# First version of the whole DLRM tower: folded third-order interaction by block-diagonal matmuls, gathers, three-layer top network, hand-placed semaphores over five engines

A Trainium2 kernel in raw Bass, reviewed for correctness before it was run.

## The reference

~~~python
import numpy as np
import jax
import jax.numpy as jnp
def _softmax(x, axis=-1):
    return jax.nn.softmax(x, axis=axis)
def _gelu(x):
    return jax.nn.gelu(x, approximate=True)
def _silu(x):
    return jax.nn.silu(x)
def _sigmoid(x):
    return jax.nn.sigmoid(x)
def _layernorm(x, axis=-1, eps=1e-05):
    m = jnp.mean(x, axis=axis, keepdims=True)
    v = jnp.var(x, axis=axis, keepdims=True)
    return (x - m) / jnp.sqrt(v + eps)
def _scatter_add(tgt, idx, src, axis=0):
    return tgt.at[idx].add(src)
def _segment_sum(src, seg, n):
    return jax.ops.segment_sum(src, seg, n)
kernel_name = 'mk_dlrm_tower_d1_rec_r8_c4f279'
def setup_inputs(seed: int=0):
    np.random.seed(seed)
    _w = jnp.asarray
    def _rec_inputs():
        import jax
        import jax.numpy as jnp
        _tk = jax.random.key(seed)
        dense_ctx = jax.random.normal(jax.random.fold_in(_tk, 190), (1024, 16), jnp.float32)
        ids = jnp.stack([jax.random.randint(jax.random.fold_in(_tk, 200 + f), (1024,), 0, v, jnp.int32) for f, v in enumerate([1000, 12500, 1250, 1000, 125000, 1250, 1000, 1250, 1000, 1250, 12500, 1000, 1250, 12500, 125000, 12500, 12500, 12500, 12500, 1250, 125000, 1250, 1000, 12500, 1000, 1000])], axis=1)
        tbl_0 = 0.05 * jax.random.normal(jax.random.fold_in(_tk, 500 + 0), (1000, 32), jnp.float32)
        tbl_1 = 0.05 * jax.random.normal(jax.random.fold_in(_tk, 500 + 1), (12500, 32), jnp.float32)
        tbl_2 = 0.05 * jax.random.normal(jax.random.fold_in(_tk, 500 + 2), (1250, 32), jnp.float32)
        tbl_3 = 0.05 * jax.random.normal(jax.random.fold_in(_tk, 500 + 3), (1000, 32), jnp.float32)
        tbl_4 = 0.05 * jax.random.normal(jax.random.fold_in(_tk, 500 + 4), (125000, 32), jnp.float32)
        tbl_5 = 0.05 * jax.random.normal(jax.random.fold_in(_tk, 500 + 5), (1250, 32), jnp.float32)
        tbl_6 = 0.05 * jax.random.normal(jax.random.fold_in(_tk, 500 + 6), (1000, 32), jnp.float32)
        tbl_7 = 0.05 * jax.random.normal(jax.random.fold_in(_tk, 500 + 7), (1250, 32), jnp.float32)
        tbl_8 = 0.05 * jax.random.normal(jax.random.fold_in(_tk, 500 + 8), (1000, 32), jnp.float32)
        tbl_9 = 0.05 * jax.random.normal(jax.random.fold_in(_tk, 500 + 9), (1250, 32), jnp.float32)
        tbl_10 = 0.05 * jax.random.normal(jax.random.fold_in(_tk, 500 + 10), (12500, 32), jnp.float32)
        tbl_11 = 0.05 * jax.random.normal(jax.random.fold_in(_tk, 500 + 11), (1000, 32), jnp.float32)
        tbl_12 = 0.05 * jax.random.normal(jax.random.fold_in(_tk, 500 + 12), (1250, 32), jnp.float32)
        tbl_13 = 0.05 * jax.random.normal(jax.random.fold_in(_tk, 500 + 13), (12500, 32), jnp.float32)
        tbl_14 = 0.05 * jax.random.normal(jax.random.fold_in(_tk, 500 + 14), (125000, 32), jnp.float32)
        tbl_15 = 0.05 * jax.random.normal(jax.random.fold_in(_tk, 500 + 15), (12500, 32), jnp.float32)
        tbl_16 = 0.05 * jax.random.normal(jax.random.fold_in(_tk, 500 + 16), (12500, 32), jnp.float32)
        tbl_17 = 0.05 * jax.random.normal(jax.random.fold_in(_tk, 500 + 17), (12500, 32), jnp.float32)
        tbl_18 = 0.05 * jax.random.normal(jax.random.fold_in(_tk, 500 + 18), (12500, 32), jnp.float32)
        tbl_19 = 0.05 * jax.random.normal(jax.random.fold_in(_tk, 500 + 19), (1250, 32), jnp.float32)
        tbl_20 = 0.05 * jax.random.normal(jax.random.fold_in(_tk, 500 + 20), (125000, 32), jnp.float32)
        tbl_21 = 0.05 * jax.random.normal(jax.random.fold_in(_tk, 500 + 21), (1250, 32), jnp.float32)
        tbl_22 = 0.05 * jax.random.normal(jax.random.fold_in(_tk, 500 + 22), (1000, 32), jnp.float32)
        tbl_23 = 0.05 * jax.random.normal(jax.random.fold_in(_tk, 500 + 23), (12500, 32), jnp.float32)
        tbl_24 = 0.05 * jax.random.normal(jax.random.fold_in(_tk, 500 + 24), (1000, 32), jnp.float32)
        tbl_25 = 0.05 * jax.random.normal(jax.random.fold_in(_tk, 500 + 25), (1000, 32), jnp.float32)
        _rk = jax.random.fold_in(_tk, 7)
        W_top1 = 0.0606339 * jax.random.normal(jax.random.fold_in(_tk, 801), (272, 512), jnp.float32)
        W_top2 = 0.0441942 * jax.random.normal(jax.random.fold_in(_tk, 802), (512, 256), jnp.float32)
        W_top3 = 0.0625 * jax.random.normal(jax.random.fold_in(_tk, 803), (256, 1), jnp.float32)
        b_top1 = jnp.zeros((512,), jnp.float32)
        b_top2 = jnp.zeros((256,), jnp.float32)
        return (dense_ctx, ids, tbl_0, tbl_1, tbl_2, tbl_3, tbl_4, tbl_5, tbl_6, tbl_7, tbl_8, tbl_9, tbl_10, tbl_11, tbl_12, tbl_13, tbl_14, tbl_15, tbl_16, tbl_17, tbl_18, tbl_19, tbl_20, tbl_21, tbl_22, tbl_23, tbl_24, tbl_25, W_top1, b_top1, W_top2, b_top2, W_top3)
    dense_ctx, ids, tbl_0, tbl_1, tbl_2, tbl_3, tbl_4, tbl_5, tbl_6, tbl_7, tbl_8, tbl_9, tbl_10, tbl_11, tbl_12, tbl_13, tbl_14, tbl_15, tbl_16, tbl_17, tbl_18, tbl_19, tbl_20, tbl_21, tbl_22, tbl_23, tbl_24, tbl_25, W_top1, b_top1, W_top2, b_top2, W_top3 = _rec_inputs()
    def _L0_rec_setup():
        import jax, jax.numpy as jnp
        import numpy as np
        M_FIELDS = 26
        H1 = 128
        H2 = 128
        BATCH = 256
        EMB_K = 32
        def _cin_layer(x_prev, x0, W, b):
            return jnp.einsum('bik,bjk,hij->bhk', x_prev, x0, W) + b[None, :, None]
        key = jax.random.key(seed)
        k0, k1, k2, k3, k4 = jax.random.split(key, 5)
        inputs = jax.random.normal(k0, (BATCH, M_FIELDS, EMB_K), dtype=jnp.float32)
        W1 = jax.random.normal(k1, (H1, M_FIELDS, M_FIELDS), dtype=jnp.float32) * 0.05
        b1 = jax.random.normal(k2, (H1,), dtype=jnp.float32) * 0.05
        W2 = jax.random.normal(k3, (H2, H1, M_FIELDS), dtype=jnp.float32) * 0.05
        b2 = jax.random.normal(k4, (H2,), dtype=jnp.float32) * 0.05
        return {'inputs': inputs, 'W1': W1, 'b1': b1, 'W2': W2, 'b2': b2}
    _L0_rec_all = _L0_rec_setup()
    _L0_rec_in = {k: v for k, v in _L0_rec_all.items() if k in ('W1', 'b1', 'W2', 'b2')}
    del _L0_rec_all
    return {'dense_ctx': dense_ctx, 'ids': ids, 'tbl_0': tbl_0, 'tbl_1': tbl_1, 'tbl_2': tbl_2, 'tbl_3': tbl_3, 'tbl_4': tbl_4, 'tbl_5': tbl_5, 'tbl_6': tbl_6, 'tbl_7': tbl_7, 'tbl_8': tbl_8, 'tbl_9': tbl_9, 'tbl_10': tbl_10, 'tbl_11': tbl_11, 'tbl_12': tbl_12, 'tbl_13': tbl_13, 'tbl_14': tbl_14, 'tbl_15': tbl_15, 'tbl_16': tbl_16, 'tbl_17': tbl_17, 'tbl_18': tbl_18, 'tbl_19': tbl_19, 'tbl_20': tbl_20, 'tbl_21': tbl_21, 'tbl_22': tbl_22, 'tbl_23': tbl_23, 'tbl_24': tbl_24, 'tbl_25': tbl_25, 'W_top1': W_top1, 'b_top1': b_top1, 'W_top2': W_top2, 'b_top2': b_top2, 'W_top3': W_top3, 'L0_rec_W1': _L0_rec_in['W1'], 'L0_rec_b1': _L0_rec_in['b1'], 'L0_rec_W2': _L0_rec_in['W2'], 'L0_rec_b2': _L0_rec_in['b2']}
def reference(dense_ctx, ids, tbl_0, tbl_1, tbl_2, tbl_3, tbl_4, tbl_5, tbl_6, tbl_7, tbl_8, tbl_9, tbl_10, tbl_11, tbl_12, tbl_13, tbl_14, tbl_15, tbl_16, tbl_17, tbl_18, tbl_19, tbl_20, tbl_21, tbl_22, tbl_23, tbl_24, tbl_25, W_top1, b_top1, W_top2, b_top2, W_top3, L0_rec_W1, L0_rec_b1, L0_rec_W2, L0_rec_b2):
    import jax
    import jax.numpy as jnp
    def _L0_rec_ref(inputs, W1, b1, W2, b2):
        import jax, jax.numpy as jnp
        import numpy as np
        M_FIELDS = 26
        H1 = 128
        H2 = 128
        BATCH = 256
        EMB_K = 32
        def _cin_layer(x_prev, x0, W, b):
            return jnp.einsum('bik,bjk,hij->bhk', x_prev, x0, W) + b[None, :, None]
        x1 = _cin_layer(inputs, inputs, W1, b1)
        x2 = _cin_layer(x1, inputs, W2, b2)
        res = jnp.concatenate([x1, x2], axis=1)
        return jnp.sum(res, axis=-1)
    e = jnp.stack([tbl_0[ids[:, 0]], tbl_1[ids[:, 1]], tbl_2[ids[:, 2]], tbl_3[ids[:, 3]], tbl_4[ids[:, 4]], tbl_5[ids[:, 5]], tbl_6[ids[:, 6]], tbl_7[ids[:, 7]], tbl_8[ids[:, 8]], tbl_9[ids[:, 9]], tbl_10[ids[:, 10]], tbl_11[ids[:, 11]], tbl_12[ids[:, 12]], tbl_13[ids[:, 13]], tbl_14[ids[:, 14]], tbl_15[ids[:, 15]], tbl_16[ids[:, 16]], tbl_17[ids[:, 17]], tbl_18[ids[:, 18]], tbl_19[ids[:, 19]], tbl_20[ids[:, 20]], tbl_21[ids[:, 21]], tbl_22[ids[:, 22]], tbl_23[ids[:, 23]], tbl_24[ids[:, 24]], tbl_25[ids[:, 25]]], axis=1)
    z = _L0_rec_ref(e, L0_rec_W1, L0_rec_b1, L0_rec_W2, L0_rec_b2)
    z = z.reshape(z.shape[0], -1)
    h = jnp.concatenate([z, dense_ctx], axis=1)
    h = jnp.maximum(h @ W_top1 + b_top1, 0.0)
    h = jnp.maximum(h @ W_top2 + b_top2, 0.0)
    y = h @ W_top3
    return y
_drawn_inputs = setup_inputs
def setup_inputs(seed=0):
    import zlib
    import numpy as np
    out = dict(_drawn_inputs(seed))
    spreads = {'b_top1': (0.0, 2.0), 'b_top2': (0.0, 0.8)}
    factors = {'tbl_0': 8.0,
     'tbl_1': 8.0,
     'tbl_2': 8.0,
     'tbl_3': 8.0,
     'tbl_4': 8.0,
     'tbl_5': 8.0,
     'tbl_6': 8.0,
     'tbl_7': 8.0,
     'tbl_8': 8.0,
     'tbl_9': 8.0,
     'tbl_10': 8.0,
     'tbl_11': 8.0,
     'tbl_12': 8.0,
     'tbl_13': 8.0,
     'tbl_14': 8.0,
     'tbl_15': 8.0,
     'tbl_16': 8.0,
     'tbl_17': 8.0,
     'tbl_18': 8.0,
     'tbl_19': 8.0,
     'tbl_20': 8.0,
     'tbl_21': 7.892,
     'tbl_22': 8.0,
     'tbl_23': 8.0,
     'tbl_24': 8.0,
     'tbl_25': 8.0,
     'L0_rec_W1': 7.81,
     'L0_rec_W2': 4.086,
     'dense_ctx': 5.608}
    for name, (base, spread) in spreads.items():
        noise = np.random.default_rng([zlib.crc32(name.encode()), seed]).standard_normal(out[name].shape)
        drawn = base * np.exp(spread * noise) if base else spread * noise
        out[name] = jnp.asarray(drawn.astype(out[name].dtype))
    for name, factor in factors.items():
        out[name] = (out[name] * factor).astype(out[name].dtype)
    return out
~~~

## The kernel

A first version; none has passed the check yet.

The kernel folds both CIN layers into one symmetric cubic form. It precomputes `M = W2·W1s`, folds it onto sorted triples l ≤ b ≤ c, and then needs only the sum over k of x_l·x_b·x_c for each batch row. VectorE builds the pair products `P` and a block-diagonal `BD`, TensorE contracts them four rows at a time, and ScalarE scatters the results into `CS0`/`CS12`, which feed the `TW` matmuls and the top MLP. Gathers, products, contraction and the previous block's MLP overlap across four blocks of 256 rows, ordered by counted semaphores.

~~~python
from contextlib import ExitStack
import concourse.bass as bass
from concourse import mybir
F32 = mybir.dt.float32
I32 = mybir.dt.int32
U32 = mybir.dt.uint32
ALU = mybir.AluOpType
ACT = mybir.ActivationFunctionType
AX_X = mybir.AxisListType.X
B = 1024
F = 26
K = 32
H = 128
DC = 16
N1 = 512
N2 = 256
TILE = 128
Q = TILE // K
NB = K
HALF = NB // 2
QUAD = 4
BLOCK = 2 * TILE
NBLK = B // BLOCK
QUADS_HALF = HALF // QUAD
QUADS_TILE = NB // QUAD
QUADS_BLK = 2 * QUADS_TILE
GROUPS = [(11, 26), (5, 11), (0, 5)]
LS = [hi for _, hi in GROUPS]
PN = [sum(F - b for b in range(lo, hi)) for lo, hi in GROUPS]
PW = max(PN)
SLOT0 = [sum(n + 1 for n in LS[:g]) for g in range(3)]
SLOTS = sum(n + 1 for n in LS)
SUBSLOT = [0, 0, LS[1] + 1]
SUBS = LS[1] + 1 + LS[2] + 1
GROUP_OF = [next(g for g, (lo, hi) in enumerate(GROUPS) if lo <= b < hi) for b in range(F)]
COL = [sum(F - x for x in range(GROUPS[GROUP_OF[b]][0], b)) for b in range(F)]
L1 = F + 1
CUT = 13
MA = CUT * F
MB = MA + (F - CUT) * (F - CUT)
MW = MB + 1
def at(i, j):
    return F * i + j if i < CUT else MA + (F - CUT) * (i - CUT) + (j - CUT)
def tower_kernel(nc, dense, ids, tables, wt1, bt1, wt2, bt2, wt3, cw1, cb1, cw2, cb2, out):
    with ExitStack() as ctx:
        def sb(name, shape, dt=F32):
            return ctx.enter_context(nc.sbuf_tensor(name, shape, dt))
        def bank(name):
            return ctx.enter_context(nc.psum_tensor(name, [128, 512], F32))
        def sem(name):
            return ctx.enter_context(nc.semaphore(name))
        P_N = HALF * 3 * PW
        CS0_N = L1 * BLOCK
        CS12_N = SUBS * BLOCK
        M_N = F * MW
        TC_N = SLOTS * PW
        W2T_N = F * H
        arena = sb("arena", [128, max(2 * P_N + CS0_N + CS12_N, M_N + TC_N + W2T_N)])
        P = arena[:, 0:2 * P_N].rearrange("p (r i c) -> p r i c", r=2, i=HALF)
        CS0 = arena[:, 2 * P_N:2 * P_N + CS0_N].rearrange("p (l b) -> p l b", b=BLOCK)
        CS12 = arena[:, 2 * P_N + CS0_N:2 * P_N + CS0_N + CS12_N].rearrange("p (l b) -> p l b", b=BLOCK)
        M = arena[:, 0:M_N].rearrange("p (l c) -> p l c", c=MW)
        Tc = arena[:, M_N:M_N + TC_N].rearrange("p (s c) -> p s c", c=PW)
        W2nat = arena[:, M_N:M_N + H * F].rearrange("p (i l) -> p i l", l=F)
        W2T = arena[:, M_N + TC_N:M_N + TC_N + W2T_N].rearrange("p (l h) -> p l h", h=H)
        E = sb("E", [128, 2, F, K])
        XT = sb("XT", [128, 2, F, NB])
        BD = sb("BD", [128, 2, NB, Q, L1])
        S = sb("S", [128, 2, F])
        TW = sb("TW", [PW, SLOTS, H])
        VT = sb("VT", [F, H])
        W1raw = sb("W1raw", [128, F, F])
        W1s = sb("W1s", [128, MW])
        ident = sb("ident", [128, 128])
        ids_all = sb("ids_all", [128, B // TILE, F], I32)
        ids_now = sb("ids_now", [128, 2, F], I32)
        rows = sb("rows", [10, 128])
        cols = sb("cols", [128, 10])
        kb = sb("kb", [128, 2])
        densN = sb("densN", [128, B // TILE, DC])
        densT = sb("densT", [DC, B])
        A1 = sb("A1", [128, 2, N1])
        A1d = sb("A1d", [DC, N1])
        A2 = sb("A2", [128, N1 // 128, N2])
        ST = sb("ST", [F, BLOCK])
        ZT = sb("ZT", [128, 2, BLOCK])
        H1T = sb("H1T", [128, N1 // 128, BLOCK])
        H2T = sb("H2T", [128, N2 // 128, BLOCK])
        Y = sb("Y", [1, B])
        pC0 = [bank("pC0a"), bank("pC0b")]
        pC12 = [bank("pC12a"), bank("pC12b")]
        pZ = bank("pZ")
        pH = [bank("pHa"), bank("pHb")]
        pG = bank("pG")
        C0v = [p[0:PN[0], 0:QUAD * Q * L1].rearrange("p (i q l) -> p i q l", q=Q, l=L1) for p in pC0]
        C12v = [p[0:PW, 0:QUAD * Q * SUBS].rearrange("p (i q l) -> p i q l", q=Q, l=SUBS) for p in pC12]
        ids_loaded = sem("ids_loaded")
        w1_loaded = sem("w1_loaded")
        w2_loaded = sem("w2_loaded")
        rows_loaded = sem("rows_loaded")
        dense_loaded = sem("dense_loaded")
        top_loaded = sem("top_loaded")
        ident_zero = sem("ident_zero")
        ident_ready = sem("ident_ready")
        ids_staged = sem("ids_staged")
        gathers_begun = sem("gathers_begun")
        gathered = [sem("gathered_even"), sem("gathered_odd")]
        zeroed = sem("zeroed")
        w1_step = sem("w1_step")
        pre_psum = sem("pre_psum")
        pre_out = sem("pre_out")
        folded = sem("folded")
        slot0_copied = sem("slot0_copied")
        e_used = sem("e_used")
        xt_ready = sem("xt_ready")
        bd_ready = sem("bd_ready")
        s_ready = sem("s_ready")
        p_ready = sem("p_ready")
        c0_done = sem("c0_done")
        c12_done = sem("c12_done")
        c0_out = sem("c0_out")
        c12_out = sem("c12_out")
        st_psum = sem("st_psum")
        st_out = sem("st_out")
        z_psum = sem("z_psum")
        z_out = sem("z_out")
        h1_psum = sem("h1_psum")
        h1_out = sem("h1_out")
        h2_psum = sem("h2_psum")
        h2_out = sem("h2_out")
        y_psum = sem("y_psum")
        y_out = sem("y_out")
        stored = sem("stored")
        PB = [pC0[0], pC0[1], pC12[0], pC12[1], pZ, pH[0], pH[1], pG]
        four = lambda n: [list(range(x, min(x + 4, n))) for x in range(0, n, 4)]
        prep = [("cols", [0])]
        prep += [("w2t", g) for g in four(F)]
        prep += [("m", [l]) for l in range(F)]
        prep += [("dense", g) for g in four(B // TILE)]
        N_M = sum(kind in ("cols", "w2t", "m") for kind, _ in prep)
        prep += [("tw", g) for g in four(SLOTS)] + [("vt", [0])]
        N_PREP = len(prep)
        W2T_OUT = 1 + len(four(F))
        def group_of_slot(s):
            return 0 if s < SLOT0[1] else 1 if s < SLOT0[2] else 2
        block = ctx.enter_context(nc.Block())
        @block.sync
        def _(sp):
            sp.dma_start(ids_all[:], ids.rearrange("(t p) f -> p t f", p=TILE)).then_inc(ids_loaded, 16)
            sp.dma_start(W2nat, cw2).then_inc(w2_loaded, 16)
            sp.dma_start(W1raw[:], cw1).then_inc(w1_loaded, 16)
            sp.dma_start(rows[0:4, :], bt1.rearrange("(a b) -> a b", b=128)).then_inc(rows_loaded, 16)
            sp.dma_start(rows[4:6, :], bt2.rearrange("(a b) -> a b", b=128)).then_inc(rows_loaded, 16)
            sp.dma_start(rows[6:8, :], wt3.rearrange("(a b) o -> a (b o)", b=128)).then_inc(rows_loaded, 16)
            sp.dma_start(rows[8:9, :], cb1.rearrange("(a b) -> a b", a=1)).then_inc(rows_loaded, 16)
            sp.dma_start(rows[9:10, :], cb2.rearrange("(a b) -> a b", a=1)).then_inc(rows_loaded, 16)
            sp.dma_start(densN[:], dense.rearrange("(t p) f -> p t f", p=TILE)).then_inc(dense_loaded, 16)
            sp.dma_start(A1[:], wt1[0:2 * H, :].rearrange("(c p) n -> p c n", p=128)).then_inc(top_loaded, 16)
            sp.dma_start(A1d[:], wt1[2 * H:2 * H + DC, :]).then_inc(top_loaded, 16)
            sp.dma_start(A2[:], wt2.rearrange("(c p) n -> p c n", p=128)).then_inc(top_loaded, 16)
            sp.wait_ge(y_out, NBLK)
            sp.dma_start(out.rearrange("b o -> o b"), Y[:]).then_inc(stored, 16)
            sp.wait_ge(stored, 16)
        @block.gpsimd
        def _(pool):
            nc.gpsimd.memset(ident[:], 0.0).then_inc(ident_zero, 1)
            pool.wait_ge(ident_zero, 1)
            nc.gpsimd.affine_select(out=ident[:], in_=ident[:], compare_op=ALU.not_equal, fill=1.0, base=0,
                                    pattern=[[-1, 128]], channel_multiplier=1).then_inc(ident_ready, 1)
            pool.wait_ge(ids_loaded, 16)
            def tile(n, s, first):
                if not first:
                    pool.wait_ge(gathered[s], 16 * F * n)
                nc.gpsimd.tensor_copy(ids_now[:, s, :],
                                      ids_all[:, bass.ds(2 * n + s, 1), :].rearrange("p o f -> p (o f)")
                                      ).then_inc(ids_staged, 1)
                pool.wait_ge(ids_staged, 2 * n + s + 1)
                if not first:
                    pool.wait_ge(e_used, 2 * n + s - 1)
                pool.sem_inc(gathers_begun, 1)
                for f in range(F):
                    nc.gpsimd.indirect_dma_start(
                        out=E[:, s, f, :], out_offset=None, in_=tables[f],
                        in_offset=bass.IndirectOffsetOnAxis(ap=ids_now[:, s, f:f + 1].bitcast(U32), axis=0),
                    ).then_inc(gathered[s], 16)
            for s in range(2):
                tile(0, s, True)
            with pool.Fori(1, NBLK) as n:
                for s in range(2):
                    tile(n, s, False)
        @block.vector
        def _(dve):
            nc.vector.memset(BD[:], 0.0).then_inc(zeroed, 1)
            dve.wait_ge(zeroed, 1)
            for s in range(2):
                for q in range(Q):
                    nc.vector.memset(BD[K * q:K * q + K, s, :, q, 0], 1.0).then_inc(zeroed, 1)
            dve.wait_ge(w1_loaded, 16)
            w1t = W1raw[:].rearrange("p i j -> p j i")
            nc.vector.tensor_tensor(W1s[:, 0:MA].rearrange("p (i j) -> p i j", j=F), W1raw[:, 0:CUT, :],
                                    w1t[:, 0:CUT, :], ALU.add).then_inc(w1_step, 1)
            nc.vector.tensor_tensor(W1s[:, MA:MB].rearrange("p (i j) -> p i j", j=F - CUT), W1raw[:, CUT:F, CUT:F],
                                    w1t[:, CUT:F, CUT:F], ALU.add).then_inc(w1_step, 1)
            dve.wait_ge(w1_step, 2)
            flat = W1raw[:].rearrange("p i j -> p (i j)")
            nc.vector.tensor_copy(W1s[:, 0:MA:F + 1], flat[:, 0:MA:F + 1]).then_inc(w1_step, 1)
            nc.vector.tensor_copy(W1s[:, MA:MB:F - CUT + 1], flat[:, at(0, 0) + (F + 1) * CUT::F + 1]).then_inc(w1_step, 1)
            dve.wait_ge(pre_out, 1)
            nc.vector.tensor_copy(W1s[:, MB:MW], cols[:, 8:9]).then_inc(w1_step, 1)
            nc.vector.tensor_scalar(kb[:], cols[:, 8:10], float(K), None, ALU.mult).then_inc(w1_step, 1)
            dve.wait_ge(pre_out, W2T_OUT)
            nc.vector.memset(Tc, 0.0).then_inc(zeroed, 1)
            dve.wait_ge(zeroed, 2 + 2 * Q)
            dve.wait_ge(w1_step, 6)
            for b in range(F):
                g = GROUP_OF[b]
                nc.vector.tensor_copy(Tc[:, SLOT0[g], COL[b]:COL[b] + F - b], W1s[:, at(b, b):at(b, b) + F - b])
            dve.wait_ge(pre_out, N_M)
            def parts(n):
                return [(x, y) for x, y in ((0, min(n, CUT)), (CUT, n)) if x < y]
            def m_rows(l, a0, a1, c0, c1):
                step = F if a0 < CUT else F - CUT
                return bass.AP(tensor=M.tensor, offset=M.offset + l * MW + at(a0, c0),
                               ap=[list(M.ap[0]), [step, a1 - a0], [1, c1 - c0]])
            def m_cols(c0, c1, a0, a1, b):
                step = F if a0 < CUT else F - CUT
                return bass.AP(tensor=M.tensor, offset=M.offset + c0 * MW + at(a0, b),
                               ap=[list(M.ap[0]), [step, a1 - a0], [MW, c1 - c0]])
            for b in range(F):
                s0, x = SLOT0[GROUP_OF[b]] + 1, COL[b]
                for a0, a1 in parts(b):
                    nc.vector.tensor_tensor(Tc[:, s0 + a0:s0 + a1, x:x + F - b], M[:, a0:a1, at(b, b):at(b, b) + F - b],
                                            m_rows(b, a0, a1, b, F), ALU.add)
                last = nc.vector.tensor_copy(Tc[:, s0 + b, x:x + F - b], M[:, b, at(b, b):at(b, b) + F - b])
            last.then_inc(folded, 1)
            dve.wait_ge(folded, 1)
            for b in range(F - 1):
                s0, x = SLOT0[GROUP_OF[b]] + 1, COL[b]
                for a0, a1 in parts(b + 1):
                    t = Tc[:, s0 + a0:s0 + a1, x + 1:x + F - b]
                    last = nc.vector.tensor_tensor(t, t, m_cols(b + 1, F, a0, a1, b), ALU.add)
            last.then_inc(folded, 1)
            dve.wait_ge(folded, 2)
            dve.wait_ge(pre_psum, N_PREP)
            nc.vector.memset(P[:, :, :, PW + PN[1]:2 * PW], 0.0).then_inc(zeroed, 1)
            def tile(n, s, first):
                dve.wait_ge(gathered[s], 16 * F * (n + 1))
                nc.vector.transpose(XT[:, s].rearrange("p f i -> p (f i)"),
                                    E[:, s].rearrange("p f k -> p (f k)")).then_inc(xt_ready, 1)
                if not first:
                    dve.wait_ge(st_psum, n)
                nc.vector.tensor_reduce(S[:, s, :], E[:, s], AX_X, ALU.add).then_inc(e_used, 1)
                dve.wait_ge(xt_ready, 2 * n + s + 1)
                if not first:
                    dve.wait_ge(c12_done, QUADS_TILE * (2 * n + s - 1))
                for q in range(Q):
                    r = slice(K * q, K * q + K)
                    last = nc.vector.tensor_copy(BD[r, s, :, q, 1:L1], XT[r, s].rearrange("p f i -> p i f"))
                last.then_inc(bd_ready, 1)
                for half in range(2):
                    if not (first and s == 0):
                        dve.wait_ge(c12_done, QUADS_HALF * (4 * n + 2 * s + half - 1))
                    i0 = HALF * half
                    for b in range(F):
                        x = PW * GROUP_OF[b] + COL[b]
                        last = nc.vector.tensor_tensor(
                            P[:, half, :, x:x + F - b],
                            XT[:, s, b:F, i0:i0 + HALF].rearrange("p c i -> p i c"),
                            XT[:, s, b, i0:i0 + HALF].unsqueeze(2).broadcast_to([128, HALF, F - b]), ALU.mult)
                    last.then_inc(p_ready, 1)
            for s in range(2):
                tile(0, s, True)
            with dve.Fori(1, NBLK) as n:
                for s in range(2):
                    tile(n, s, False)
        @block.scalar
        def _(act):
            for i, (kind, g) in enumerate(prep):
                src = PB[i % len(PB)]
                if kind == "cols":
                    dst, view = cols[:], src[:, 0:10]
                elif kind == "w2t":
                    dst, view = W2T[:, g[0]:g[-1] + 1, :], src[:, 0:len(g) * H].rearrange("p (l h) -> p l h", h=H)
                elif kind == "m":
                    dst, view = M[:, g[0], :], src[:, 0:MW]
                elif kind == "dense":
                    dst, view = densT[:, g[0] * TILE:(g[-1] + 1) * TILE], src[0:DC, 0:len(g) * TILE]
                elif kind == "tw":
                    dst, view = TW[:, g[0]:g[-1] + 1, :], src[0:PW, 0:len(g) * H].rearrange("p (s h) -> p s h", h=H)
                else:
                    dst, view = VT[:], src[0:F, 0:H]
                act.wait_ge(pre_psum, i + 1)
                nc.scalar.copy(dst, view).then_inc(pre_out, 1)
            def quad(n, s, j):
                v = QUADS_BLK * n + QUADS_TILE * s + j
                i0 = TILE * s + QUAD * j
                act.wait_ge(c0_done, v + 1)
                for i in range(QUAD):
                    last = nc.scalar.copy(CS0[0:PN[0], :, i0 + i:i0 + i + TILE - K + 1:K].rearrange("p l q -> p q l"),
                                          C0v[j % 2][:, i])
                last.then_inc(c0_out, 1)
                act.wait_ge(c12_done, v + 1)
                for i in range(QUAD):
                    last = nc.scalar.copy(CS12[0:PW, :, i0 + i:i0 + i + TILE - K + 1:K].rearrange("p l q -> p q l"),
                                          C12v[j % 2][:, i])
                last.then_inc(c12_out, 1)
            def mlp1(n):
                for c in range(2):
                    act.wait_ge(h1_psum, 2 * n + c + 1)
                    for d in range(2):
                        last = nc.scalar.activation(H1T[:, 2 * c + d, :], pH[c][:, BLOCK * d:BLOCK * (d + 1)], ACT.Relu,
                                                    bias=cols[:, 2 * c + d:2 * c + d + 1])
                    last.then_inc(h1_out, 1)
            def mlp2(n):
                act.wait_ge(h2_psum, n + 1)
                for d in range(2):
                    last = nc.scalar.activation(H2T[:, d, :], pG[:, BLOCK * d:BLOCK * (d + 1)], ACT.Relu,
                                                bias=cols[:, 4 + d:5 + d])
                last.then_inc(h2_out, 1)
            def mlp3(n):
                act.wait_ge(y_psum, n + 1)
                nc.scalar.copy(Y[:, bass.ds(n * BLOCK, BLOCK)], pH[0][0:1, 0:BLOCK]).then_inc(y_out, 1)
            def row_sums(n):
                act.wait_ge(st_psum, n + 1)
                nc.scalar.copy(ST[:], pG[0:F, 0:BLOCK]).then_inc(st_out, 1)
            def z_rows(n):
                act.wait_ge(z_psum, n + 1)
                for d in range(2):
                    last = nc.scalar.activation(ZT[:, d, :], pZ[:, BLOCK * d:BLOCK * (d + 1)], ACT.Identity,
                                                bias=kb[:, d:d + 1])
                last.then_inc(z_out, 1)
            def blk(n, first):
                for j in range(QUADS_TILE):
                    quad(n, 0, j)
                if not first:
                    mlp1(n - 1)
                for j in range(QUADS_TILE):
                    quad(n, 1, j)
                    if j == QUADS_HALF:
                        row_sums(n)
                if not first:
                    mlp2(n - 1)
                z_rows(n)
                if not first:
                    mlp3(n - 1)
            act.wait_ge(w1_step, 6)
            blk(0, True)
            with act.Fori(1, NBLK) as n:
                blk(n, False)
            mlp1(NBLK - 1)
            mlp2(NBLK - 1)
            mlp3(NBLK - 1)
        @block.tensor
        def _(pe):
            pe.wait_ge(ident_ready, 1)
            for i, (kind, g) in enumerate(prep):
                dst = PB[i % len(PB)]
                if i >= len(PB):
                    pe.wait_ge(pre_out, i - len(PB) + 1)
                if kind == "cols":
                    pe.wait_ge(rows_loaded, 16 * 5)
                    last = nc.tensor.transpose(dst[:, 0:10], rows[:], ident[0:10, 0:10])
                elif kind == "w2t":
                    pe.wait_ge(w2_loaded, 16)
                    for x, l in enumerate(g):
                        last = nc.tensor.transpose(dst[:, x * H:(x + 1) * H], W2nat[:, :, l], ident[:])
                elif kind == "m":
                    if g[0] == 0:
                        pe.wait_ge(w1_step, 5)
                        pe.wait_ge(pre_out, W2T_OUT)
                    last = nc.tensor.matmul(dst[:, 0:MW], W2T[:, g[0], :], W1s[:], start=True, stop=True)
                elif kind == "dense":
                    pe.wait_ge(dense_loaded, 16)
                    for x, t in enumerate(g):
                        last = nc.tensor.transpose(dst[0:DC, x * TILE:(x + 1) * TILE], densN[:, t, :], ident[:])
                elif kind == "tw":
                    pe.wait_ge(folded, 2)
                    for x, s in enumerate(g):
                        last = nc.tensor.transpose(dst[0:PW, x * H:(x + 1) * H], Tc[:, s, :], ident[:])
                else:
                    last = nc.tensor.transpose(dst[0:F, 0:H], M[:, :, MB], ident[:])
                last.then_inc(pre_psum, 1)
            pe.wait_ge(pre_out, N_PREP)
            def tile(n, s, first):
                pe.wait_ge(bd_ready, 2 * n + s + 1)
                for j in range(QUADS_TILE):
                    half = j // QUADS_HALF
                    v = QUADS_BLK * n + QUADS_TILE * s + j
                    if s == 1 and j == QUADS_HALF:
                        row_sums(n)
                    if j % QUADS_HALF == 0:
                        pe.wait_ge(p_ready, 4 * n + 2 * s + half + 1)
                    for g in range(3):
                        if g < 2 and not (first and s == 0 and j < 2):
                            pe.wait_ge([c0_out, c12_out][g], v - 1)
                        for i in range(QUAD):
                            step = QUAD * j + i
                            view = C0v[j % 2][:, i] if g == 0 else \
                                C12v[j % 2][:, i, :, SUBSLOT[g]:SUBSLOT[g] + LS[g] + 1]
                            last = nc.tensor.matmul(view, P[:, half, step % HALF, PW * g:PW * (g + 1)],
                                                    BD[:, s, step, :, 0:LS[g] + 1], start=True, stop=True)
                        if g == 0:
                            last.then_inc(c0_done, 1)
                    last.then_inc(c12_done, 1)
            def row_sums(n):
                pe.wait_ge(e_used, 2 * n + 2)
                for s in range(2):
                    last = nc.tensor.transpose(pG[0:F, s * TILE:(s + 1) * TILE], S[:, s, :], ident[:])
                last.then_inc(st_psum, 1)
            def z_rows(n):
                pe.wait_ge(c0_out, QUADS_BLK * (n + 1))
                pe.wait_ge(c12_out, QUADS_BLK * (n + 1))
                pe.wait_ge(st_out, n + 1)
                moving = [(slot, CS0, slot) for slot in range(SLOT0[1])]
                moving += [(slot, CS12, slot - SLOT0[1]) for slot in range(SLOT0[1], SLOTS)]
                z1 = [m for m in moving if m[0] in SLOT0]
                z2 = [m for m in moving if m[0] not in SLOT0]
                for x, (slot, cs, l) in enumerate(z1):
                    r = PN[group_of_slot(slot)]
                    nc.tensor.matmul(pZ[:, 0:BLOCK], TW[0:r, slot, :], cs[0:r, l, :], start=(x == 0),
                                     stop=(x == len(z1) - 1))
                for x, (slot, cs, l) in enumerate(z2):
                    r = PN[group_of_slot(slot)]
                    nc.tensor.matmul(pZ[:, BLOCK:2 * BLOCK], TW[0:r, slot, :], cs[0:r, l, :], start=(x == 0), stop=False)
                nc.tensor.matmul(pZ[:, BLOCK:2 * BLOCK], VT[:], ST[:], start=False, stop=True).then_inc(z_psum, 1)
            def mlp1(n, dense_cols):
                pe.wait_ge(z_out, n + 1)
                for c in range(N1 // 128):
                    o = pH[c // 2][:, BLOCK * (c % 2):BLOCK * (c % 2 + 1)]
                    w = slice(128 * c, 128 * (c + 1))
                    nc.tensor.matmul(o, A1[:, 0, w], ZT[:, 0, :], start=True, stop=False)
                    nc.tensor.matmul(o, A1[:, 1, w], ZT[:, 1, :], start=False, stop=False)
                    last = nc.tensor.matmul(o, A1d[:, w], dense_cols, start=False, stop=True)
                    if c % 2:
                        last.then_inc(h1_psum, 1)
            def mlp2(n):
                pe.wait_ge(h1_out, 2 * n + 2)
                for d in range(N2 // 128):
                    for c in range(N1 // 128):
                        last = nc.tensor.matmul(pG[:, BLOCK * d:BLOCK * (d + 1)], A2[:, c, 128 * d:128 * (d + 1)],
                                                H1T[:, c, :], start=(c == 0), stop=(c == N1 // 128 - 1))
                last.then_inc(h2_psum, 1)
            def mlp3(n):
                pe.wait_ge(h2_out, n + 1)
                for d in range(N2 // 128):
                    last = nc.tensor.matmul(pH[0][0:1, 0:BLOCK], cols[:, 6 + d:7 + d], H2T[:, d, :],
                                            start=(d == 0), stop=(d == N2 // 128 - 1))
                last.then_inc(y_psum, 1)
            def blk(n, first):
                tile(n, 0, first)
                if not first:
                    mlp1(n - 1, densT[:, bass.ds((n - 1) * BLOCK, BLOCK)])
                tile(n, 1, first)
                if not first:
                    mlp2(n - 1)
                z_rows(n)
                if not first:
                    mlp3(n - 1)
            pe.wait_ge(top_loaded, 16 * 3)
            blk(0, True)
            with pe.Fori(1, NBLK) as n:
                blk(n, False)
            pe.wait_ge(y_out, NBLK - 1)
            mlp1(NBLK - 1, densT[:, (NBLK - 1) * BLOCK:B])
            mlp2(NBLK - 1)
            mlp3(NBLK - 1)
_TABLES = [f"tbl_{f}" for f in range(26)]
_OTHERS = ["dense_ctx", "ids", "W_top1", "b_top1", "W_top2", "b_top2", "W_top3",
           "L0_rec_W1", "L0_rec_b1", "L0_rec_W2", "L0_rec_b2"]
def kernel(**inputs):
    import numpy as _np
    import concourse.bacc as _bacc
    from concourse import mybir as _mybir
    from concourse.bass_utils import run_bass_kernel_spmd as _run
    nc = _bacc.Bacc("TRN2", target_bir_lowering=False, num_devices=1)
    arrays, aps = {}, {}
    for name in _TABLES + _OTHERS:
        a = _np.ascontiguousarray(inputs[name])
        arrays[f"in_{name}"] = a
        aps[name] = nc.dram_tensor(f"in_{name}", a.shape, _mybir.dt.from_np(a.dtype), kind="ExternalInput").ap()
    y = nc.dram_tensor("out_y", (1024, 1), _mybir.dt.float32, kind="ExternalOutput").ap()
    o = {n: aps[n] for n in _OTHERS}
    tower_kernel(nc, o["dense_ctx"], o["ids"], [aps[t] for t in _TABLES], o["W_top1"], o["b_top1"], o["W_top2"],
                 o["b_top2"], o["W_top3"], o["L0_rec_W1"], o["L0_rec_b1"], o["L0_rec_W2"], o["L0_rec_b2"], y)
    r = _run(nc, [arrays], core_ids=[0])
    return r.results[0]["out_y"]
~~~

## The check

The check is the build for the chip, then a run in the instruction-level simulator with its race detector on. The run must end, and the outputs must be finite and agree with the reference within bounds. The ways it can end:

A. it passes
B. a data race: two accesses to the same memory (SBUF, PSUM or DRAM) that nothing orders, a PSUM bank conflict among them
C. a semaphore race: a wait that different increments can meet, or an increment or clear that is not ordered with a wait and can change what the wait sees
D. deadlock or hang: instructions wait on each other for ever, whether the build finds the cycle, the simulator stops, or the run times out
E. NaN or inf turns up in an output or on the way
F. wrong values: finite, but they differ from the reference by more than the check allows
G. a read of memory that was never written or still holds another tile's data, or an access out of bounds
H. the build refuses the kernel: no space, an operand or instruction that the hardware rules do not allow, or a check of the builder such as low-precision accumulation
I. the chip stops the program with an error

## The review, before the run

**Space.** The arena is max(23040, 21936) floats. All SBUF tensors come to about 191.9 kB per partition, below the roughly 208 KiB usable. The eight PSUM tensors fill the eight banks, and the widest quad view is 4·4·27 = 432 of 512 columns.

**Arena overlay.** `P` covers [0, 11520) over `M`. DVE writes it only after `dve.wait_ge(folded, 2)` and `dve.wait_ge(pre_psum, N_PREP)`, with N_PREP = 49. `CS0` and `CS12` lie over the tail of `M`, `Tc` and `W2T`. ACT writes them after `c0_done`, which follows PE's last prep read and DVE's fold. `Tc` replaces `W2nat` after `pre_out` ≥ 8, when all seven `w2t` copies are out. Safe.

**Prep counts.** `zeroed` is 1+8+1 = 10 against `2 + 2 * Q`. `w1_step` reaches 6, and PE needs 5. Bank i%8 is reused after `pre_out` ≥ i−7. `tw` waits for `folded` 2, which needs N_M = 34 copies, all issued earlier. No cycle.

**Gathers.** `gathered[s]` gains 416 per trip. Batch n+1 on a slot is issued only after 416(n+1) has arrived, so DVE's wait can be met only by complete batches. `e_used` ≥ 2n+s−1 frees the slot's previous tile. The transpose that also reads `E` precedes the reduce on the same in-order engine.

**P, BD, XT, S.** With t = 2n+s, `BD[:, s]` waits for `c12_done` ≥ 8(t−1), which covers tile t−2. A `P` half with index h waits for 4(h−1), which covers h−2. `XT` is read back after `xt_ready`, and its overwrite is covered through the previous tile's `c12_done` waits. `S` waits for `st_psum` ≥ n.

**Quad banks.** `c0_out` and `c12_out` ≥ v−1 free the bank used at v−2. Eight quads per tile keeps parity across tiles.

**Least-trusted place: `pG` and `pH[0]`, reused without a direct wait.**
- `mlp2(n-1)` overwrites `pG` after `row_sums(n)` but does not wait on `st_out`. At j=7 PE has waited for `c12_out` ≥ 16n+14, the increment of ACT's quad j=5. ACT issues that after its `row_sums(n)` copy, so the order holds.
- `mlp1(n-1)` overwrites `pH[0]` after `mlp3(n-2)`. In `tile(n,0)` at j=2 PE waits for `c0_out` ≥ 16n+1, which ACT reaches after its `mlp3(n-2)` copy. After the loop the explicit `pe.wait_ge(y_out, NBLK - 1)` does the same.
- `pZ` is covered by `z_out`. `ZT`, `H1T`, `H2T`, `ST` and `CS*` are covered by ACT's earlier waits on `h1_psum`, `h2_psum`, `y_psum` and `z_psum`.

**Accumulation groups.** Each group in a shared bank (`pZ`, `pH`, `pG`) finishes before the next `start=True`. The Trainium skill's PSUM page says such a start clears written-bits and not data, so finished halves survive.

**Algebra.** For sorted triples the fold gives M[l,(b,c)], plus M[b,(l,c)] if l<b, plus M[c,(l,b)] if b<c, which handles equal indices correctly. `at`, `m_rows` and `m_cols` use step 26 below CUT and 13 above. The diagonal slices have 13 elements each. The slot 0 columns give z1, `VT`·`ST` carries b1 into z2, and `kb` adds 32·b. The 32×32 VectorE transpose maps (q,i),(f,k) to (q,k),(f,i), and the `CS` columns i0+i+32q match the batch order.

**Uninitialised reads.** Group 1 has 111 of 120 products, and `P[..., 231:240]` is zeroed. `Tc` is zeroed before filling. `M` has all 508 columns. All ten `rows` are loaded under one total of 80.

**Deadlock.** PE and ACT visit quads, mlp1, row sums, mlp2, z and mlp3 in compatible orders. In its tiles, DVE waits on PE only for earlier tiles. SP's wait for `y_out` = 4 is reached.

**Build.** Operands start at partitions 0/32/64/96, and free patterns stay within four dimensions. Residual risk is in builder calls that the code alone cannot confirm: register-valued waits in `Fori`, `sem_inc`, and the positional `tensor_reduce` arguments. Unused `slot0_copied` and `s_ready` are harmless, since `folded` and `e_used` cover those hazards.

**Numerics.** Everything is fp32, with sums of moderate terms.

Chances: A 64%, B 9%, C 4%, D 3%, E 1%, F 4%, G 3%, H 11%, I 1%.

Forecast: A

## The result

The version passed the check.

## Why

The pass is the only run shown, and no run with a part left out is shown. It settles that the kernel builds, ends, raises no race report and agrees within the bounds. Which line is necessary is read from the code, and every slip below is not run.

**Tail of the top network.** `mlp3(n)` writes `pH[0][0:1, 0:BLOCK]`, a bank that `mlp1(n + 1)` writes again.
- Inside the loop, `tile(n, 0, first)` orders this. At j=2, v is 16n+2, so PE waits for `c0_out` ≥ 16n+1. ACT gives that increment after its `mlp3(n - 2)` copy at the end of block n−1.
- After the loop no further tile follows. ACT runs `z_rows(3)` before `mlp3(2)`, so `z_out` ≥ 4 does not cover that copy.
- `pe.wait_ge(y_out, NBLK - 1)` supplies the order. Without it, PE's `mlp1(3)` could write `pH[0]` while ACT copies `Y` out of it.

**`pG`, shared by row sums and second layer.** PE's `mlp2(n - 1)` has no wait on `st_out`. At j=7 of the second tile, v−1 is 16n+14. ACT reaches that `c12_out` count at its quad j=5, after `if j == QUADS_HALF: row_sums(n)`. Moving ACT's row sums behind its last quad would remove this cover.

**Quad banks.** `pe.wait_ge([c0_out, c12_out][g], v - 1)` means quads up to v−2 have been copied, and v−2 used the same bank. A wait for `v - 2` would let PE write the bank that ACT still reads. Group 2 needs no wait because it shares the `pC12` bank with group 1.

**`P` and `BD`.** With half index h = 4n+2s+half, DVE waits for `c12_done` ≥ 4(h−1), which finishes half h−2, the last user of that slot. `BD` waits for 8(t−1), which finishes tile t−2. One half less on the `P` wait could let DVE overwrite operands PE still reads.

**The arena.**
- `P` lies in [0, 11520) over `M`, which ends at 13208. DVE holds back until `folded` 2 and `pre_psum` 49, after PE's last read of `M` for `VT`.
- `CS0` and `CS12` are written only after `c0_done`, and PE starts tiles only after `pre_out` 49.

**`Tc`.** `nc.vector.memset(Tc, 0.0)` matters for values. Slots with l > b are never filled by the folds. Floats 3328 to 5399 of `Tc` lie beyond `W2nat` and nothing else writes them first. Without the memset the unfilled entries there would be NaN in the simulator. The memset itself waits for `W2T_OUT` = 8, when `W2nat` has been read.

**Fold on one engine.** The second fold reads what the first wrote. `dve.wait_ge(folded, 1)` stands between them, and `zeroed` and `w1_step` do the same earlier.

**Gathers.** All 26 gathers of a tile share one semaphore, but both waiters use only full totals of 416. A slot's next batch is issued only after the previous total has arrived, so a mix of batches cannot meet a wait.

**Algebra.** For l ≤ b ≤ c the folds add M[l,(b,c)], M[b,(l,c)] when l<b, and M[c,(l,b)] when b<c. `VT` carries the first layer's bias into the second, and `kb` carries 32 times each bias.

The evidence does not give the error margin.

## On a chip

The Trainium skill's page "VectorE: DVE Perf Modes" names a trn2 fault in which high-rate completion increments from one engine can deadlock another. This code has PE and ACT each raise two semaphores per quad, and nothing shown says whether that rate is high enough or how the kernel behaves or performs on a chip.

## The review in hindsight

The forecast was right. The step that decided it was the section on `pG` and `pH[0]`: it did not stop at finding no direct wait, but computed `c12_out` ≥ 16n+14 and `c0_out` ≥ 16n+1 and matched each to ACT's program order. It also noted that after the loop `pe.wait_ge(y_out, NBLK - 1)` gives the same order. It did not spell out why `z_out` is not enough there, namely that ACT runs `z_rows` before `mlp3`.

Two places are thinner than the rest. Numerics got a single line, "with sums of moderate terms", with no sizes behind it, though the tables and CIN weights are scaled up several times. Under uninitialised reads it listed two memsets side by side as if they carried the same weight. `z_rows` reads only `cs[0:r, l, :]` with r = 111 for group 1, so the rows made from `P[..., 231:240]` are never used, and those bytes already held finite `M` data. The `Tc` memset, by contrast, keeps never-written memory out of the matmuls. Neither point affected the verdict.

## What to carry to other kernels

When a PSUM bank is reused without a wait on its own reader, find the count the writer did wait for and, where a compute instruction of the reader's engine gives it, place that increment in the reader's program order before or after the read. Check the code after a loop separately, because the waits that covered the reuse inside the loop may not be executed there. When many DMAs in flight share a semaphore, check that each wait is for the full total and that no later batch is issued before that total is in.
